# A change to a kernel

A Trainium2 kernel in raw Bass. Each change is traced through the code before it is run; then its result is given, and at the end why.

## The inputs

The reference program's inputs, by name, type and shape:

~~~text
L0_attn_x: float32 [1, 4096, 256]
L0_attn_Wqkv: float32 [256, 768]
L0_attn_bqkv: float32 [768]
L0_attn_gamma_q: float32 [256]
L0_attn_beta_q: float32 [256]
L0_attn_gamma_k: float32 [256]
L0_attn_beta_k: float32 [256]
L0_attn_Wo: float32 [256, 256]
L0_attn_bo: float32 [256]
L0_ffn_sg_w: float32 [512, 256]
L0_ffn_su_w: float32 [512, 256]
L0_ffn_sd_w: float32 [256, 512]
L0_ffn_router_w: float32 [8, 256]
L0_ffn_routing_bias: float32 [8]
L0_ffn_wg: float32 [8, 512, 256]
L0_ffn_wu: float32 [8, 512, 256]
L0_ffn_wd: float32 [8, 256, 512]
~~~

## The kernel

This version passes the check below. Parts that the changes do not touch are left out, as marked.

~~~python
from contextlib import ExitStack
import concourse.bass as bass
from concourse import mybir
ALU = mybir.AluOpType
ACT = mybir.ActivationFunctionType
AX_X = mybir.AxisListType.X
F32 = mybir.dt.float32
F32R = mybir.dt.float32r
I32 = mybir.dt.int32
P = 128
HEADS = 16
D = 16
# ... lines 13 to 18 stand in the diff
        self.round = it + d // buffers
        self.parity = d % buffers
        self.later = not isinstance(self.round, int) or self.round > 0
def wait(eng, sem, value):
# ... lines 23 to 29 stand in the diff
    E = ffn_w.shape[0] - 1
    I = ffn_w.shape[2] // (3 * halves)
    inner = I // P
    GU, DN = 2 * halves * I, inner * C
# ... lines 34 to 40 stand in the diff
    assert slot_tiles >= tiles * TOP_K + E - 1 and slot_tiles % 2 == 0 and tiles % 4 == 0
    assert 2 * E <= early - 2
# ... lines 43 to 48 stand in the diff
        def sem(name):
            return ctx.enter_context(nc.semaphore(name))
        psum = ctx.enter_context(nc.psum_tensor("psum", [P, 8, 512], F32))
        bank = [psum[:, n, :] for n in range(8)]
        qk_ps = qkT_ps = bank[0]
# ... lines 54 to 63 left out
        hT_ps = bank[3].rearrange("p (m t) -> p m t", m=inner)
        y_ps = bank[4][:, 0:C]
        ident = sb("ident", [P])
        ones = sb("ones", [P])
        before = sb("before", [P])
        eps_ln = sb("eps_ln", [1])
# ... lines 70 to 81 stand in the diff
        f_moments = sb("f_moments", [2, 4, 2])
        f_std = sb("f_std", [2, 4])
# ... lines 84 to 94 stand in the diff
        hT_sb = sb("hT_sb", [inner, P])
        y_sb = sb("y_sb", [2, C])
        add_sb = sb("add_sb", [2, C])
        with ExitStack() as place:
            shared_raw = sb("shared_raw", [2, CHUNK], stack=place)
        shared_lo = sb("shared_lo", [2, CHUNK], F32R)
        shared_hi = sb("shared_hi", [2, CHUNK], F32R)
        with ExitStack() as place:
# ... lines 103 to 163 left out
        max1, max2, first, p_sum, p_inv = (room(tiles) for _ in range(5))
        position_f = room(TOP_K, tiles)
# ... lines 166 to 169 left out
        with ExitStack() as place:
            own_sb = sb("own_sb", [2, 4, C], stack=place)
            got_sb = sb("got_sb", [2, TOP_K, 4, C], stack=place)
            out_sb = sb("out_sb", [2, 4, C], stack=place)
        with ExitStack() as place:
            raw = []
            for what in ("gate", "up"):
                sb(what + "_hi_place", [E * CHUNK], stack=place)
                raw.append(sb(what + "_raw", [E, CHUNK], stack=place))
# ... lines 179 to 194 stand in the diff
         av_done,
         den_done, inv_den_done, attn_done, state_ready, wo_mm, xb_done, res_done, ln_stats_done, ln_carry_done, ln_aggr_done,
# ... lines 197 to 204 stand in the diff
        send_loaded = [sem(f"send_loaded{b}") for b in range(2)]
        sent = [sem(f"sent{b}") for b in range(2)]
        in_loaded = [sem(f"in_loaded{b}") for b in range(2)]
# ... lines 208 to 214 stand in the diff
                  (bo_sb[:, :], bo.partition_broadcast(P)), (wo_sb[:, :, :], wo), (router_sb[:, :, :], router),
                  (router_bias_sb[:, :], router_bias.rearrange("(e n) -> e n", n=1))]
# ... lines 217 to 224 stand in the diff
        def row_tiles(dram, n, count):
            return dram.rearrange("(n j p) c -> n p j c", p=P, j=count)[bass.ds(n, 1)].rearrange("n p j c -> p (n j) c")
        def row_tile(dram, n):
            return dram.rearrange("(n p) c -> n p c", p=P)[bass.ds(n, 1), :, :].rearrange("n p c -> p (n c)")
        block = ctx.enter_context(nc.Block())
        @block.sync
        def _(sp):
            def load_xT(t, wait_free=True):
                if wait_free:
                    sp.wait_ge(v_mm, t.index - 1)
                sp.dma_start(xT_sb[:, t.parity, :, :], xT[bass.ds(t.index, 1)].rearrange("n p a t -> p (n a) t")
                             ).then_inc(xT_loaded[t.parity], 16)
            def load_x(t, wait_free=True):
                if wait_free:
                    sp.wait_ge(xb_done, t.index - 1)
                sp.dma_start(x_sb[:, t.parity, :], x[bass.ds(t.index, 1)].rearrange("n p c -> p (n c)")
                             ).then_inc(x_loaded[t.parity], 16)
            load_xT(Tile(0, 0), False)
            sp.dma_start(wqkv_sb[:, :, :], wqkv).then_inc(wqkv_loaded, 16)
            load_xT(Tile(0, 1), False)
            for dst, src in params:
                sp.dma_start(dst, src).then_inc(params_loaded, 16)
            load_x(Tile(0, 0), False)
            load_x(Tile(0, 1), False)
            with sp.Fori(1, tiles // 2) as it:
                for d in range(2):
                    load_xT(Tile(it, d))
                    load_x(Tile(it, d))
# ... lines 253 to 266 stand in the diff
            for n in range(2):
                load_in(Tile(0, n), x1_rows, n, False)
            for n in range(2):
                load_send(Tile(0, n))
                load_add(Tile(0, n), n, False)
                load_in(Tile(0, n + 2), x1_rows, n + 2)
            with sp.Fori(1, pairs // 2) as it:
                for d in range(2):
# ... lines 275 to 294 stand in the diff
                ahead, half = divmod(n - routed_end, 2)
                if ahead >= 1 and half == 0:
                    load_own(ahead - 1)
                load_add(Tile(0, n), n - slot_tiles)
                if n + 2 < ffn_tiles:
                    load_in(Tile(0, n + 2), x1_rows, n + 2 - slot_tiles)
            for q in range((tiles - early) // 2 - 1, quads):
                load_own(q)
        @block.gpsimd
        def _(pool):
            fills = [(ident, 0.0), (head_block, 1.0), (head_of_pair, 1.0), (causal, 1.0), (before, 1.0), (ones, 1.0)]
            for dst, value in fills:
                pool.memset(dst[:, :], value).then_inc(consts_set, 1)
            pool.wait_ge(consts_set, len(fills))
            blocks = head_block[:, :].rearrange("p (h d) -> p h d", d=D)
            def select(m, op, fill, base, pattern, by_row):
                pool.affine_select(out=m, in_=m, compare_op=op, fill=fill, base=base, pattern=pattern,
                                   channel_multiplier=by_row).then_inc(masks_set, 1)
# ... lines 313 to 316 left out
            pool.memset(v_pair[:, :, :, :], 0.0).then_inc(masks_set, 1)
            pool.wait_ge(masks_set, 5)
            select(blocks, ALU.is_ge, 0.0, D - 1, [[D, hpg], [0, D]], -1)
            pool.wait_ge(masks_set, 6)
            by_pair = head_block[:, :].rearrange("p (j r d) -> p r j d", r=2, d=D)
            pool.tensor_tensor(head_of_pair[:, :], by_pair[:, :, 0, 0], by_pair[:, :, 1, 0], ALU.add).then_inc(masks_set, 1)
            for j in range(2, hpg // 2):
                pool.wait_ge(masks_set, 5 + j)
                pool.tensor_tensor(head_of_pair[:, :], head_of_pair[:, :], by_pair[:, :, j, 0], ALU.add).then_inc(masks_set, 1)
            pool.iota(countdown[:, :], pattern=[[-1, E]], base=E, channel_multiplier=0,
# ... lines 327 to 332 stand in the diff
                i, b = t.index, t.parity
                pool.wait_ge(v_copied, i + 1)
                wait(pool, av_done, i - 1)
                pool.tensor_tensor(v_view(v_pair[:, b, :, :]), v_raw[:, :].rearrange("p (j r d) -> p j r d", r=2, d=D),
                                   bqkv_sb[:, 2 * C:3 * C].rearrange("p (j r d) -> p j r d", r=2, d=D),
                                   ALU.add).then_inc(v_ready, 1)
                for a in range(halves):
                    pool.wait_ge(ker_done, i * 4 + a + 1)
                    wait(pool, score_mm, i * 4 - 4)
                    pool.tensor_tensor(q_pair[:, b, a, :, :],
                                       kerT[:, b, a, :].unsqueeze(1).broadcast_to([P, 2, P]),
                                       head_of_pair[:, :].unsqueeze(2).broadcast_to([P, 2, P]),
                                       ALU.mult).then_inc(qexp_done, 1)
                pool.wait_ge(norm_done, i * 2 + 2)
                wait(pool, ktok_done, i - 1)
                pool.tensor_tensor(k_affine[:, b, :], qkn[:, b, C:2 * C], gk_sb[:, :], ALU.mult).then_inc(affine_done, 1)
                pool.wait_ge(affine_done, i * 2 + 1)
                pool.tensor_tensor(k_affine[:, b, :], k_affine[:, b, :], bk_sb[:, :], ALU.add).then_inc(affine_done, 1)
                pool.wait_ge(scan_done, i * 2 + 2)
                wait(pool, av_done, i - 1)
                pool.tensor_tensor(prod[:, b, :, :], kerT[:, b, 0:halves, :], ksumT[:, b, :, :],
                                   ALU.mult).then_inc(prod_done, 1)
                pool.wait_ge(x_loaded[b], t.round * 16 + 16)
                wait(pool, res_done, i - 1)
                pool.tensor_tensor(xb_sb[:, b, :], x_sb[:, b, :], bo_sb[:, :], ALU.add).then_inc(xb_done, 1)
            tile_side(Tile(0, 0))
            tile_side(Tile(0, 1))
            with pool.Fori(1, tiles // 2) as it:
                tile_side(Tile(it, 0))
                tile_side(Tile(it, 1))
            def carry(done, count):
                wait(pool, done, count)
                pool.tensor_tensor(turn[:, :], ones[:, 0:1], ones[:, 0:1], ALU.mult).then_inc(done, 1)
            def columns(x, u, count):
                return x[:, :, bass.ds(u.index * count, count)]
# ... lines 368 to 375 stand in the diff
                    for k in range(TOP_K):
                        pool.indirect_dma_start(
                            out=slot_rows, in_=send_sb[:, b, j, :], in_offset=None,
# ... lines 379 to 412 stand in the diff
                i, b = t.index, t.parity
                pe.wait_ge(xT_loaded[b], t.round * 16 + 16)
                wait(pe, ker_done, i * 4)
                for a in range(halves):
                    mm = pe.matmul(qk_ps, xT_sb[:, b, a, :], wqkv_sb[:, a, 0:2 * C], start=a == 0, stop=a == halves - 1)
                mm.then_inc(qk_mm, 1)
            def values(t):
                i, b = t.index, t.parity
                wait(pe, v_copied, i)
                wait(pe, logit_done, i - 2)
                for a in range(halves):
                    mm = pe.matmul(v_ps, xT_sb[:, b, a, :], wqkv_sb[:, a, 2 * C:3 * C], start=a == 0, stop=a == halves - 1)
                mm.then_inc(v_mm, 1)
# ... lines 426 to 431 left out
            def score(t):
                i, b = t.index, t.parity
                pe.wait_ge(ker_done, i * 4 + 4)
                for a in range(halves):
# ... lines 436 to 438 left out
                    for j in range(hpg // 2):
                        rows = slice(j * VH, (j + 1) * VH)
# ... lines 441 to 445 left out
            def attend(t):
# ... lines 447 to 451 left out
                for a in range(halves):
# ... lines 453 to 457 left out
                    for j in range(hpg // 2):
                        rows = slice(j * VH, (j + 1) * VH)
# ... lines 460 to 476 left out
            def project(t, after=None):
                i, b = t.index, t.parity
                if after:
                    pe.wait_ge(v_copied, after.index + 1)
# ... lines 481 to 512 left out
            pe.wait_ge(zero_set, 1)
            pe.matmul(bank[6][:, 0:halves * VH], zero_rows[:, 0:P], zero_rows[:, 0:halves * VH], start=True, stop=False,
                      skip_group_check=True)
            pe.wait_ge(wqkv_loaded, 16)
            qk(Tile(0, 0))
            values(Tile(0, 0))
            pe.wait_ge(masks_set, MASKS)
            pe.wait_ge(params_loaded, ALL_PARAMS)
# ... lines 521 to 536 left out
            def turn_in(t):
                i, b = t.index, t.parity
                pe.wait_ge(in_loaded[b], t.round * 16 + 16)
                wait(pe, in_lo_done, i)
                for a in range(halves):
                    mm = pe.transpose(inT_ps[:, a, :], in_sb[:, b, a * P:(a + 1) * P], ident[:, :])
                mm.then_inc(inT_mm, 1)
            def gate_up(t, e):
                i, b = t.index, t.parity
                pe.wait_ge(in_lo_done, i + 1)
                wait(pe, h_done, i)
                for which, dst in ((GATE, gate_ps), (UP, up_ps)):
# ... lines 549 to 552 left out
                    for a in range(halves):
                        words = slice(a * I, (a + 1) * I)
# ... lines 555 to 557 left out
                    mm.then_inc(gu_mm, 1)
            def turn_h(t):
                i = t.index
                pe.wait_ge(h_done, i + 1)
                wait(pe, hT_done, i)
                for m in range(inner):
                    mm = pe.transpose(hT_ps[:, m, :], h_sb[:, m * P:(m + 1) * P], ident[:, :])
                mm.then_inc(hT_mm, 1)
            def down(t, e):
                i = t.index
                pe.wait_ge(hT_done, i + 1)
                wait(pe, y_done, i)
# ... lines 570 to 573 left out
                mm.then_inc(y_mm, 1)
            def ffn_step(now, e=None, last=None, e_last=None, after=None):
                gate_up(now, e)
                if after:
                    turn_in(after)
                if last:
                    down(last, e_last() if callable(e_last) else e_last)
                turn_h(now)
            def own_step(it, d):
                ffn_step(Tile(it, d), None, Tile(it, d - 1), None, Tile(it, d + 1))
            pe.wait_ge(down_loaded, 16)
            pe.wait_ge(lo_done, 2)
# ... lines 586 to 589 left out
            pe.matmul(total_ps, ones[:, :], flat(member), start=True, stop=True).then_inc(total_mm, 1)
# ... lines 591 to 597 left out
            pe.wait_ge(lo_done, 2 * E + 2)
# ... lines 599 to 619 left out
        def _(act):
            act.dma_start(shared_raw[:, :, :], ffn_w[E, :, 0:GU].rearrange("p (w n) -> p w n", w=2)).then_inc(gu_loaded, 16)
            def split_hi(e, which):
                dst, src = (w[which][:, bass.ds(e, 1), :].rearrange("p e n -> p (e n)") for w in (high, raw))
                act.activation(dst, src, ACT.Copy).then_inc(hi_done, 1)
# ... lines 625 to 661 left out
            def x1_out(t):
                i, b = t.index, t.parity
                act.wait_ge(x1_done, i + 1)
                act.dma_start(row_tile(x1_rows, i), x1_sb[:, b, :]).then_inc(x1_stored[b], 16)
# ... lines 666 to 688 left out
            act.wait_ge(params_loaded, ALL_PARAMS)
# ... lines 690 to 695 left out
            act.wait_ge(gu_loaded, 16)
            for which in (GATE, UP):
                act.activation(shared_hi[:, which, :], shared_raw[:, which, :], ACT.Copy).then_inc(hi_done, 1)
            fill = slot_rows.rearrange("(n p r) c -> n p (r c)", p=P, r=ZERO_TILES)
            for n in range(ZERO_FILLS):
                act.dma_start(fill[n], zero_rows[:, :]).then_inc(zero_filled, 16)
            act.dma_start(down_sb[:, :, :], ffn_w[:, :, GU:].rearrange("e p n -> p e n")).then_inc(down_loaded, 16)
# ... lines 703 to 715 left out
            def load_expert(e):
                for which in (GATE, UP):
                    act.dma_start(raw[which][:, bass.ds(e, 1), :].rearrange("p e n -> p (e n)"),
                                  ffn_w[bass.ds(e, 1), :, which * CHUNK:(which + 1) * CHUNK].rearrange("e p n -> p (e n)")
                                  ).then_inc(gu_loaded, 16)
            act.wait_ge(state_ready, tiles + 1)
            load_expert(0)
            def copy_in(t):
                i, b = t.index, t.parity
                act.wait_ge(inT_mm, i + 1)
                wait(act, gu_mm, i * 2 - 2)
                act.activation(in_hi[:, b, :, :], inT_ps, ACT.Copy).then_inc(in_hi_done, 1)
            def silu(t):
                i = t.index
                act.wait_ge(gu_mm, i * 2 + 1)
                wait(act, hT_mm, i)
                act.activation(h_sb[:, :], gate_ps, ACT.Silu).then_inc(silu_done, 1)
            def copy_h(t):
                i = t.index
                act.wait_ge(hT_mm, i + 1)
                wait(act, y_mm, i)
                act.activation(hT_sb[:, :, :], hT_ps, ACT.Copy).then_inc(hT_done, 1)
            def copy_y(t):
                i, b = t.index, t.parity
# ... lines 740 to 749 stand in the diff
                    if load:
                        load_expert(t.round + 1)
                split_hi(t.round, t.parity)
            def ffn_step(now, after=None, last=None, n=None, routed=False, chunk=False, load=True, between=None):
                silu(now)
                if after:
                    copy_in(after)
                if between:
                    between()
# ... lines 759 to 766 stand in the diff
                act.wait_ge(f_aggr_done, q * 4 + 4)
                wait(act, f_inv_done, q - 1)
                act.activation(f_std[:, q % 2, :], f_moments[:, q % 2, :, 1], ACT.Sqrt,
                               bias=eps_ln[:, :]).then_inc(f_std_done, 1)
            def normalise_quad(q):
                b = q % 2
                act.wait_ge(f_shift_done, q + 1)
                wait(act, out_stored[b], q // 2 * 16)
                for j in range(4):
                    act.activation(out_sb[:, b, j, :], own_sb[:, b, j, :], ACT.Identity, scale=f_inv[:, b, j:j + 1],
                                   bias=f_shift[:, b, j:j + 1]).then_inc(out_done, 1)
            def store_quad(q):
                act.wait_ge(out_done, q * 4 + 4)
                act.dma_start(row_tiles(out, q, 4), out_sb[:, q % 2, :, :]).then_inc(out_stored[q % 2], 16)
# ... lines 781 to 783 left out
            ffn_step(Tile(0, 1), Tile(0, 2), Tile(0, 0), 0, chunk=True)
            ffn_step(Tile(0, 2), Tile(0, 3), Tile(0, 1), 1, chunk=True)
            with act.Fori(1, E - 2) as it:
                for d in (1, 2):
                    ffn_step(Tile(it, d), Tile(it, d + 1), Tile(it, d - 1), it * 2 + d - 1, chunk=True)
            for n in range(2 * E - 3, 2 * E):
                ffn_step(Tile(0, n), Tile(0, n + 1), Tile(0, n - 1), n - 1, chunk=True, load=False)
            for n in range(2 * E, early + 1):
# ... lines 792 to 798 stand in the diff
                between = None if q < 0 else (lambda: normalise_quad(q)) if half else (lambda: deviations(q))
                ffn_step(t, Tile(0, n + 1) if n + 1 < ffn_tiles else None, Tile(0, n - 1), n - 1 - slot_tiles,
# ... lines 801 to 807 stand in the diff
                store_quad(q)
            for b in range(2):
                act.wait_ge(out_stored[b], 16 * (quads // 2))
        @block.vector
        def _(dve):
            def split_lo(t):
                part_hi, part_lo, part_raw = (w[t.parity][:, bass.ds(t.round, 1), :].rearrange("p e n -> p (e n)")
                                              for w in (high, low, raw))
                dve.wait_ge(hi_done, t.index + 3)
                dve.tensor_tensor(part_lo, part_raw, part_hi.bitcast(F32), ALU.subtract).then_inc(lo_done, 1)
            def bias_qk(t):
# ... lines 819 to 821 left out
                dve.tensor_tensor(qk_sb[:, :], qk_ps, bqkv_sb[:, 0:2 * C], ALU.add).then_inc(qk_biased, 1)
# ... lines 823 to 826 left out
            def qk_moments(t):
                dve.wait_ge(stats_done, t.index * 2 + 2)
                wait(dve, qk_carry_done, t.index)
                dve.tensor_tensor(carried[:, 0:1], ones[:, 0:1], ones[:, 0:1], ALU.mult).then_inc(qk_carry_done, 1)
                for n in range(2):
                    dve.bn_aggr(moments[:, n, :], stats[:, n, :]).then_inc(aggr_done, 1)
            def qk_scales(t):
                i = t.index
                dve.wait_ge(std_done, i + 1)
                dve.tensor_scalar(std_eps[:, :], std[:, :], EPS_ATTN, None, ALU.add).then_inc(std_eps_done, 1)
# ... lines 837 to 839 left out
                dve.scalar_tensor_tensor(out=shift[:, :], in0=moments[:, :, 0], scalar=-1.0, in1=inv_std[:, :],
                                         op0=ALU.mult, op1=ALU.mult).then_inc(shift_done, 1)
            def mask(t, j):
# ... lines 843 to 845 left out
                dve.tensor_tensor(
                    scores[:, b, :, :].rearrange("p (a j r) t -> p j a r t", a=halves, r=2)[:, j],
                    score_ps[:, j, :].rearrange("p (a r t) -> p a r t", a=halves, r=2),
                    causal[:, :].unsqueeze(1).unsqueeze(1).broadcast_to([P, halves, 2, P]), ALU.mult).then_inc(mask_done, 1)
            def key_sums(t):
# ... lines 851 to 854 left out
                for a in range(halves):
                    dve.tensor_tensor_scan(ksumT[:, b, a, :], ones[:, :], kerT[:, b, halves + a, :],
                                           ksumT[:, 1 - b, a, P - 1:P], ALU.mult, ALU.add).then_inc(scan_done, 1)
            def attn_out(t):
# ... lines 859 to 864 left out
                dve.tensor_tensor(attnT[:, b, :, :], num_ps, inv_den[:, :, :], ALU.mult).then_inc(attn_done, 1)
            def add_state(t):
                i = t.index
                dve.wait_ge(av_done, i + 1)
                dve.tensor_tensor(state[:, :, :].rearrange("p a (r d) -> p a r d", d=D),
                                  state_ps.rearrange("p a (r d) -> p a r d", d=D),
                                  head_of_pair[:, :].unsqueeze(1).unsqueeze(3).broadcast_to([P, halves, 2, D]),
                                  ALU.mult).then_inc(state_ready, 1)
            def residual(t):
# ... lines 874 to 877 left out
                dve.tensor_tensor(res[:, :], wo_ps, xb_sb[:, b, :], ALU.add).then_inc(res_done, 1)
# ... lines 879 to 881 left out
            def x1_moments(t):
                dve.wait_ge(ln_stats_done, t.index + 1)
                wait(dve, ln_carry_done, t.index)
                dve.tensor_tensor(carried[:, 1:2], ones[:, 0:1], ones[:, 0:1], ALU.mult).then_inc(ln_carry_done, 1)
                dve.bn_aggr(ln_moments[:, :], ln_stats[:, :]).then_inc(ln_aggr_done, 1)
            def make_x1(t):
# ... lines 888 to 891 left out
                if not isinstance(t.round, int) or t.round > 0:
                    dve.wait_ge(x1_stored[b], t.round * 16)
                    dve.wait_ge(x1T_mm, i - 1)
                dve.tensor_scalar(x1_sb[:, b, :], res[:, :], ln_moments[:, 0:1], ln_inv[:, 0:1],
                                  ALU.subtract, ALU.mult).then_inc(x1_done, 1)
# ... lines 897 to 913 left out
            dve.memset(zero_rows[:, :], 0.0).then_inc(zero_set, 1)
# ... lines 915 to 919 left out
            dve.wait_ge(masks_set, MASKS)
            dve.wait_ge(params_loaded, ALL_PARAMS)
# ... lines 922 to 927 left out
            for which in (GATE, UP):
                dve.wait_ge(hi_done, which + 1)
                dve.tensor_tensor(shared_lo[:, which, :], shared_raw[:, which, :], shared_hi[:, which, :].bitcast(F32),
                                  ALU.subtract).then_inc(lo_done, 1)
# ... lines 932 to 959 left out
            dve.tensor_tensor(member, onehot1, onehot2, ALU.add).then_inc(member_done, 1)
            def low_in(t):
                i, b = t.index, t.parity
                dve.wait_ge(in_hi_done, i + 1)
                dve.tensor_tensor(in_lo[:, b, :, :], inT_ps, in_hi[:, b, :, :].bitcast(F32),
                                  ALU.subtract).then_inc(in_lo_done, 1)
            def hidden(t):
                i = t.index
                dve.wait_ge(silu_done, i + 1)
                dve.wait_ge(gu_mm, i * 2 + 2)
                dve.tensor_tensor(h_sb[:, :], up_ps, h_sb[:, :], ALU.mult).then_inc(h_done, 1)
            def sum_y(t, late):
                i, b = t.index, t.parity
                dve.wait_ge(y_mm, i + 1)
                dve.wait_ge(add_loaded[b], t.round * 16 + 16 - (slot_tiles // 2 * 16 if late else 0))
                if not isinstance(t.round, int) or t.round > 0:
# ... lines 976 to 985 stand in the diff
                    split_lo(now)
            low_in(Tile(0, 0))
            ffn_step(Tile(0, 0), Tile(0, 1), chunk=True)
            link(dve.tensor_tensor(p_sum, max1, max2, ALU.add))
            link(dve.reciprocal(p_inv, p_sum))
            link(dve.tensor_tensor(weight[:, 0, :], max1, p_inv, ALU.mult))
            link(dve.tensor_tensor(weight[:, 1, :], max2, p_inv, ALU.mult))
# ... lines 993 to 1003 left out
            link(dve.tensor_scalar(slot_base, slot_base, float(P), None, ALU.mult))
            link(dve.tensor_tensor(position, running_by_expert.rearrange("p e i -> p i e"),
                                   totals_by_expert.rearrange("p e i -> p i e"), ALU.subtract))
            link(dve.tensor_tensor(position, position, over_tiles(slot_base), ALU.add))
            link(dve.tensor_tensor(position, rank_ps.rearrange("p (i e) -> p i e", e=E), position, ALU.add))
            for k, onehot in enumerate((onehot1, onehot2)):
# ... lines 1010 to 1015 stand in the diff
            link(dve.tensor_reduce(expert_f, expert_cmp, AX_X, ALU.add))
            dve.tensor_scalar(expert_i[:, :], expert_f, float(E - 1), None, ALU.min).then_inc(experts_done, 1)
            ffn_step(Tile(0, 1), Tile(0, 2), Tile(0, 0), EARLY, chunk=True)
            ffn_step(Tile(0, 2), Tile(0, 3), Tile(0, 1), EARLY, chunk=True)
            with dve.Fori(1, E - 1) as it:
                for d in (1, 2):
                    ffn_step(Tile(it, d), Tile(it, d + 1), Tile(it, d - 1), EARLY, chunk=True)
# ... lines 1023 to 1037 stand in the diff
                            dve.wait_ge(mix_done, q * 8 + half * 4 + j % 2 + 1)
                        dve.scalar_tensor_tensor(out=own_sb[:, b, j, :], in0=got_sb[:, b, k, j, :],
                                                 scalar=weight_sb[:, b, k, j:j + 1], in1=own_sb[:, b, j, :],
                                                 op0=ALU.mult, op1=ALU.add).then_inc(mix_done, 1)
                wait(dve, f_aggr_done, q * 4)
                for j in (2 * half, 2 * half + 1):
                    dve.wait_ge(mix_done, q * 8 + half * 4 + 3 + j % 2)
                    dve.bn_stats(f_stats[:, j, :], own_sb[:, b, j, :]).then_inc(f_stats_done, 1)
            def quad_moments(q):
                dve.wait_ge(f_stats_done, q * 4 + 4)
                wait(dve, f_shift_done, q - 1)
                for j in range(4):
                    dve.bn_aggr(f_moments[:, q % 2, j, :], f_stats[:, j, :]).then_inc(f_aggr_done, 1)
            def quad_scales(q):
                b = q % 2
                dve.wait_ge(f_std_done, q + 1)
                wait(dve, out_done, q * 4 - 4)
                dve.reciprocal(f_inv[:, b, :], f_std[:, b, :]).then_inc(f_inv_done, 1)
                dve.wait_ge(f_inv_done, q + 1)
                dve.scalar_tensor_tensor(out=f_shift[:, b, :], in0=f_moments[:, b, :, 0], scalar=-1.0,
                                         in1=f_inv[:, b, :], op0=ALU.mult, op1=ALU.mult).then_inc(f_shift_done, 1)
# ... lines 1059 to 1073 left out
def kernel(L0_attn_x, L0_attn_Wqkv, L0_attn_bqkv, L0_attn_gamma_q, L0_attn_beta_q, L0_attn_gamma_k,
# ... lines 1075 to 1080 left out
    B, T, C = x.shape
    tiles, halves = B * T // P, C // P
    E = L0_ffn_wg.shape[0]
    slot_tiles = tiles * TOP_K + E
# ... lines 1085 to 1088 left out
    rows = x.reshape(tiles, P, C)
    columns = [np.asarray(v).reshape(halves, P).T
               for v in (L0_attn_gamma_q, L0_attn_gamma_k, L0_attn_beta_q, L0_attn_beta_k)]
    arrays = {
# ... lines 1093 to 1103 left out
        "ffn_w": np.stack([expert_rows(L0_ffn_wg[e], L0_ffn_wu[e], L0_ffn_wd[e]) for e in range(E)]
                          + [expert_rows(L0_ffn_sg_w, L0_ffn_su_w, L0_ffn_sd_w)]),
    }
    arrays = {name: np.ascontiguousarray(a) for name, a in arrays.items()}
# ... lines 1108 to 1115 stand in the diff
~~~

## The check

Each version is built for the chip and then run in the instruction-level simulator with its race detector on. The run must end, and the outputs must be finite and agree with the reference within bounds. A version can fail by a data race, a semaphore race, a deadlock, NaN or inf, wrong values, a read of memory that it has not written, or a refusal by the build. The simulator fills memory that was never written with NaN and refuses most reads of bytes that still belong to an earlier tile.

## Change 1, to the kernel above

~~~diff
--- before.py
+++ after.py
@@ -13,6 +13,7 @@
 EPS_LN = 1e-5
 EPS_ATTN = 1e-6
 TOP_K = 2
+EARLY_MORE = 4
 class Tile:
     def __init__(self, it, d, buffers=2):
         self.index = it * buffers + d
@@ -23,7 +24,7 @@
     if not isinstance(value, int) or value > 0:
         eng.wait_ge(sem, value)
 def post_ln_block(nc, xT, x, wqkv, bqkv, gb_cols, gk_row, bk_row, wo, bo, router, router_bias, ffn_w,
-                  out, x1_rows, sum_rows, slot_rows, slot_y):
+                  out, x1_rows, sum_rows, slot_rows, routed_y):
     tiles, _, C = x.shape
     halves = C // P
     hpg = P // D
@@ -34,7 +35,7 @@
     CHUNK = GU // 2
     slot_tiles = slot_rows.shape[0] // P
     ffn_tiles = tiles + slot_tiles
-    early = tiles // 2 + 2
+    early = tiles // 2 + EARLY_MORE
     routed_end = early + slot_tiles
     pairs = tiles // 2
     quads = tiles // 4
@@ -43,6 +44,8 @@
     TE = tiles * E
     VH = 2 * D
     VB = 3 * VH
+    ROW = C + 2
+    FIRST_RESULT = slot_tiles * P + 1
     with ExitStack() as ctx:
         def sb(name, shape, dt=F32, stack=ctx, partitions=P):
             return stack.enter_context(nc.sbuf_tensor(name, [partitions, *shape], dt))
@@ -70,12 +73,19 @@
         eps_attn = sb("eps_attn", [1])
         countdown = sb("countdown", [E])
         slot_number = sb("slot_number", [slot_tiles])
+        words = sb("words", [2, tiles])
+        expected = sb("expected", [2, slot_tiles])
+        value_if = sb("value_if", [2, slot_tiles])
         router_bias_sb = sb("router_bias_sb", [1], partitions=E)
         weight = sb("weight", [TOP_K, tiles])
         position_i = sb("position_i", [TOP_K, tiles], I32)
         expert_i = sb("expert_i", [slot_tiles], I32, partitions=1)
-        index_sb = sb("index_sb", [2, TOP_K, 4], I32)
+        index_sb = sb("index_sb", [2, TOP_K, 2], I32)
         weight_sb = sb("weight_sb", [2, TOP_K, 4])
+        back_eq = sb("back_eq", [2])
+        back_add = sb("back_add", [2])
+        back_row = sb("back_row", [2])
+        back_index = sb("back_index", [2], I32)
         turn = sb("turn", [1])
         carried = sb("carried", [2])
         f_stats = sb("f_stats", [4, 6])
@@ -84,11 +94,11 @@
         f_inv = sb("f_inv", [2, 4])
         f_shift = sb("f_shift", [2, 4])
         down_sb = sb("down_sb", [E + 1, DN])
-        send_sb = sb("send_sb", [2, 2, C])
+        send_sb = sb("send_sb", [2, 2, ROW])
         with ExitStack() as place:
-            ZERO_TILES = 12
-            zero_rows = sb("zero_rows", [ZERO_TILES * C], stack=place)
-        in_sb = sb("in_sb", [2, C])
+            ZERO_TILES = 9
+            zero_rows = sb("zero_rows", [ZERO_TILES * ROW], stack=place)
+        in_sb = sb("in_sb", [2, ROW])
         in_hi = sb("in_hi", [2, halves, P], F32R)
         in_lo = sb("in_lo", [2, halves, P], F32R)
         h_sb = sb("h_sb", [I])
@@ -179,16 +189,16 @@
         gate_hi, gate_lo, up_hi, up_lo = (sb(name, [E, CHUNK], F32R) for name in ("gate_hi", "gate_lo", "up_hi", "up_lo"))
         high, low = (gate_hi, up_hi), (gate_lo, up_lo)
         GATE, UP = 0, 1
-        names = """consts_set masks_set wqkv_loaded params_loaded gu_loaded zero_set zero_filled down_loaded hi_done lo_done
+        names = """consts_set masks_set tables_set wqkv_loaded params_loaded gu_loaded zero_set zero_filled down_loaded hi_done lo_done
             qk_mm v_mm qk_biased v_copied v_ready stats_done qk_carry_done aggr_done std_done std_eps_done inv_std_done shift_done norm_done
             qkT_mm ker_done qexp_done scan_done prod_done affine_done ktok_done score_mm mask_done num_mm av_done
             den_done inv_den_done attn_done state_ready wo_mm xb_done res_done ln_stats_done ln_carry_done ln_aggr_done
             ln_std_done ln_inv_done x1_done x1T_mm x1T_done logit_mm logit_done
             eps_set sums_zeroed logitsT_mm probs_done route member_done rank_mm total_mm position_done experts_done
-            index_set turn_done inT_mm in_hi_done in_lo_done gu_mm silu_done h_done hT_mm hT_done y_mm y_done
-            gather_set f_turn_done mix_done f_stats_done f_aggr_done f_std_done f_inv_done f_shift_done out_done"""
+            index_set words_set turn_done back_cmp_done back_add_done back_row_done back_set y_turn_done inT_mm in_hi_done in_lo_done gu_mm silu_done h_done hT_mm hT_done y_mm y_done
+            weights_set mix_done f_stats_done f_aggr_done f_std_done f_inv_done f_shift_done out_done"""
         s = {n: sem(n) for n in names.split()}
-        (consts_set, masks_set, wqkv_loaded, params_loaded, gu_loaded, zero_set, zero_filled, down_loaded, hi_done, lo_done,
+        (consts_set, masks_set, tables_set, wqkv_loaded, params_loaded, gu_loaded, zero_set, zero_filled, down_loaded, hi_done, lo_done,
          qk_mm, v_mm, qk_biased, v_copied, v_ready, stats_done, qk_carry_done, aggr_done, std_done, std_eps_done, inv_std_done, shift_done,
          norm_done,
          qkT_mm, ker_done, qexp_done, scan_done, prod_done, affine_done, ktok_done, score_mm, mask_done, num_mm,
@@ -197,8 +207,8 @@
          ln_std_done, ln_inv_done, x1_done, x1T_mm, x1T_done, logit_mm, logit_done,
          eps_set, sums_zeroed, logitsT_mm, probs_done, route, member_done, rank_mm, total_mm, position_done,
          experts_done,
-         index_set, turn_done, inT_mm, in_hi_done, in_lo_done, gu_mm, silu_done, h_done, hT_mm, hT_done, y_mm, y_done,
-         gather_set, f_turn_done, mix_done, f_stats_done, f_aggr_done, f_std_done, f_inv_done, f_shift_done, out_done) = s.values()
+         index_set, words_set, turn_done, back_cmp_done, back_add_done, back_row_done, back_set, y_turn_done, inT_mm, in_hi_done, in_lo_done, gu_mm, silu_done, h_done, hT_mm, hT_done, y_mm, y_done,
+         weights_set, mix_done, f_stats_done, f_aggr_done, f_std_done, f_inv_done, f_shift_done, out_done) = s.values()
         xT_loaded = [sem(f"xT_loaded{b}") for b in range(2)]
         x_loaded = [sem(f"x_loaded{b}") for b in range(2)]
         x1_stored = [sem(f"x1_stored{b}") for b in range(2)]
@@ -208,7 +218,6 @@
         add_loaded = [sem(f"add_loaded{b}") for b in range(2)]
         y_stored = [sem(f"y_stored{b}") for b in range(2)]
         own_loaded = [sem(f"own_loaded{b}") for b in range(2)]
-        gathered = [sem(f"gathered{b}") for b in range(2)]
         out_stored = [sem(f"out_stored{b}") for b in range(2)]
         params = [(gb_sb[:, :, :], gb_cols), (bqkv_sb[:, :], bqkv.partition_broadcast(P)),
                   (gk_sb[:, :], gk_row.partition_broadcast(P)), (bk_sb[:, :], bk_row.partition_broadcast(P)),
@@ -217,8 +226,9 @@
         ALL_PARAMS = 16 * len(params)
         ZERO_FILLS = slot_tiles // ZERO_TILES
         assert ZERO_FILLS * ZERO_TILES == slot_tiles
-        MASKS = 11
-        GOT = 16 * 4 * TOP_K
+        MASKS = 11 + 2
+        GOT = 16 * (1 + TOP_K)
+        TABLES = 3
         SENT = 16 * 2 * TOP_K
         def v_view(ap):
             return ap.rearrange("p j (r c) -> p j r c", r=2)[:, :, :, 0:D]
@@ -253,14 +263,19 @@
             def load_in(t, rows, n, wait_free=True):
                 if wait_free:
                     sp.wait_ge(inT_mm, t.index - 1)
-                sp.dma_start(in_sb[:, t.parity, :], row_tile(rows, n)).then_inc(in_loaded[t.parity], 16)
+                sp.dma_start(in_sb[:, t.parity, 0:C], row_tile(rows, n)).then_inc(in_loaded[t.parity], 16)
+            def load_slots(t):
+                if isinstance(t.index, int):
+                    sp.wait_ge(inT_mm, t.index - 1)
+                wait(sp, back_row_done, t.index - 1 - early)
+                sp.dma_start(in_sb[:, t.parity, :], row_tile(slot_rows, t.index - early)).then_inc(in_loaded[t.parity], 16)
             def load_add(t, n, wait_free=True):
                 if wait_free:
                     sp.wait_ge(y_done, t.index - 1)
                 sp.dma_start(add_sb[:, t.parity, :], row_tile(x1_rows, n)).then_inc(add_loaded[t.parity], 16)
             def load_send(u):
                 wait(sp, sent[u.parity], u.round * SENT)
-                sp.dma_start(send_sb[:, u.parity, :, :], row_tiles(x1_rows, u.index, 2)).then_inc(send_loaded[u.parity], 16)
+                sp.dma_start(send_sb[:, u.parity, :, 0:C], row_tiles(x1_rows, u.index, 2)).then_inc(send_loaded[u.parity], 16)
             for b in range(2):
                 sp.wait_ge(x1_stored[b], 16 * (tiles // 2))
             sp.wait_ge(zero_filled, 16 * ZERO_FILLS)
@@ -275,20 +290,26 @@
                     load_send(Tile(it, d))
                     load_add(Tile(it, d), Tile(it, d).index)
                     load_in(Tile(it, d + 2), x1_rows, Tile(it, d + 2).index)
-            assert early == pairs + 2
             for n in range(pairs, early):
                 load_add(Tile(0, n), n)
+                if n + 2 < early:
+                    load_in(Tile(0, n + 2), x1_rows, n + 2)
             for b in range(2):
                 sp.wait_ge(sent[b], SENT * (pairs // 2))
-            with sp.Fori(early // 2, routed_end // 2) as it:
+            for n in range(early, early + 2):
+                load_slots(Tile(0, n))
+            with sp.Fori(early // 2 + 1, routed_end // 2) as it:
                 for d in range(2):
-                    t = Tile(it, d)
-                    load_in(t, slot_rows, t.index - early)
+                    load_slots(Tile(it, d))
             def load_own(q):
                 wait(sp, out_done, q * 4 - 4)
                 for b in range(2):
                     sp.wait_ge(y_stored[b], (q * 2 + 2 + slot_tiles // 2) * 16)
                 sp.dma_start(own_sb[:, q % 2, :, :], row_tiles(sum_rows, q, 4)).then_inc(own_loaded[q % 2], 16)
+                wait(sp, mix_done, q * 8 - 8)
+                for k in range(TOP_K):
+                    results = routed_y[FIRST_RESULT + k * tiles * P:FIRST_RESULT + (k + 1) * tiles * P, :]
+                    sp.dma_start(got_sb[:, q % 2, k, :, :], row_tiles(results, q, 4)).then_inc(own_loaded[q % 2], 16)
             for n in range(routed_end, routed_end + 2):
                 load_in(Tile(0, n), x1_rows, n - slot_tiles)
             for n in range(routed_end, ffn_tiles):
@@ -327,6 +348,14 @@
                       allow_small_or_imprecise_dtypes=True).then_inc(masks_set, 1)
             pool.iota(slot_number[:, :], pattern=[[1, slot_tiles]], base=0, channel_multiplier=0,
                       allow_small_or_imprecise_dtypes=True).then_inc(masks_set, 1)
+            pool.iota(expected[:, 0, :], pattern=[[P, slot_tiles]], base=1, channel_multiplier=1,
+                      allow_small_or_imprecise_dtypes=True).then_inc(masks_set, 1)
+            pool.iota(value_if[:, 1, :], pattern=[[P, slot_tiles]], base=1, channel_multiplier=1,
+                      allow_small_or_imprecise_dtypes=True).then_inc(masks_set, 1)
+            pool.memset(expected[:, 1, :], 0.0).then_inc(tables_set, 1)
+            pool.memset(value_if[:, 0, :], float(tiles * P)).then_inc(tables_set, 1)
+            pool.iota(words[:, 1, :], pattern=[[P, tiles]], base=FIRST_RESULT, channel_multiplier=1,
+                      allow_small_or_imprecise_dtypes=True).then_inc(tables_set, 1)
             pool.wait_ge(masks_set, MASKS)
             pool.wait_ge(params_loaded, ALL_PARAMS)
             def tile_side(t):
@@ -368,8 +397,10 @@
             def send(u):
                 i, b = u.index, u.parity
                 wait(pool, sent[b], u.round * SENT)
-                pool.tensor_copy(index_sb[:, b, :, 0:2], columns(position_i, u, 2)).then_inc(index_set, 1)
+                pool.tensor_copy(index_sb[:, b, :, :], columns(position_i, u, 2)).then_inc(index_set, 1)
+                pool.tensor_copy(send_sb[:, b, :, C:ROW].rearrange("p j w -> p w j"), columns(words, u, 2)).then_inc(words_set, 1)
                 pool.wait_ge(index_set, i + 1)
+                pool.wait_ge(words_set, i + 1)
                 pool.wait_ge(send_loaded[b], u.round * 16 + 16)
                 carry(turn_done, i)
                 for j in range(2):
@@ -379,34 +410,32 @@
                             out_offset=bass.IndirectOffsetOnAxis(ap=index_sb[:, b, k, j:j + 1], axis=0)
                         ).then_inc(sent[b], 16)
             pool.wait_ge(zero_filled, 16 * ZERO_FILLS)
-            pool.wait_ge(position_done, 1)
+            pool.wait_ge(tables_set, TABLES)
+            pool.wait_ge(position_done, 2)
             for n in range(2):
                 send(Tile(0, n))
             with pool.Fori(1, pairs // 2) as it:
                 for d in range(2):
                     send(Tile(it, d))
-            def fetch(u):
-                i, b = u.index, u.parity
-                wait(pool, mix_done, i * 8 - 8)
-                pool.tensor_copy(index_sb[:, b, :, :], columns(position_i, u, 4)).then_inc(gather_set, 1)
-                pool.tensor_copy(weight_sb[:, b, :, :], columns(weight, u, 4)).then_inc(gather_set, 1)
-                pool.wait_ge(gather_set, i * 2 + 2)
-                carry(f_turn_done, i)
-                for j in range(4):
-                    for k in range(TOP_K):
-                        pool.indirect_dma_start(
-                            out=got_sb[:, b, k, j, :], out_offset=None, in_=slot_y,
-                            in_offset=bass.IndirectOffsetOnAxis(ap=index_sb[:, b, k, j:j + 1], axis=0)
-                        ).then_inc(gathered[b], 16)
-            for b in range(2):
-                pool.wait_ge(sent[b], SENT * (pairs // 2))
-            for b in range(2):
-                pool.wait_ge(y_stored[b], 16 * (routed_end // 2))
-            for n in range(2):
-                fetch(Tile(0, n))
-            with pool.Fori(1, quads // 2) as it:
+            def send_back(t):
+                m, b = t.index - early, t.parity
+                pool.wait_ge(back_row_done, m + 1)
+                pool.wait_ge(y_stored[b], t.round * 16)
+                pool.tensor_tensor(back_index[:, b:b + 1], back_row[:, b:b + 1], ones[:, 0:1], ALU.mult).then_inc(back_set, 1)
+                pool.wait_ge(back_set, m + 1)
+                pool.wait_ge(y_done, t.index + 1)
+                carry(y_turn_done, m)
+                pool.indirect_dma_start(
+                    out=routed_y, in_=y_sb[:, b, :], in_offset=None,
+                    out_offset=bass.IndirectOffsetOnAxis(ap=back_index[:, b:b + 1], axis=0)).then_inc(y_stored[b], 16)
+            for n in range(early, early + 2):
+                send_back(Tile(0, n))
+            with pool.Fori(early // 2 + 1, routed_end // 2) as it:
                 for d in range(2):
-                    fetch(Tile(it, d))
+                    send_back(Tile(it, d))
+            for q in range(quads):
+                wait(pool, mix_done, q * 8 - 8)
+                pool.tensor_copy(weight_sb[:, q % 2, :, :], weight[:, :, q * 4:q * 4 + 4]).then_inc(weights_set, 1)
         @block.tensor
         def _(pe):
             def qk(t):
@@ -740,10 +769,10 @@
                 act.wait_ge(y_mm, i + 1)
                 act.wait_ge(y_stored[b], t.round * 16)
                 act.activation(y_sb[:, b, :], y_ps, ACT.Copy).then_inc(y_done, 1)
-            def store_y(t, rows, n):
+            def store_y(t, n):
                 i, b = t.index, t.parity
                 act.wait_ge(y_done, i + 1)
-                act.dma_start(row_tile(rows, n), y_sb[:, b, :]).then_inc(y_stored[b], 16)
+                act.dma_start(row_tile(sum_rows, n), y_sb[:, b, :]).then_inc(y_stored[b], 16)
             def split_hi_chunk(t, load=True):
                 if t.parity == 0:
                     act.wait_ge(gu_loaded, t.round * 32 + 48)
@@ -759,8 +788,8 @@
                 if last and routed:
                     copy_y(last)
                 copy_h(now)
-                if last:
-                    store_y(last, slot_y if routed else sum_rows, n)
+                if last and not routed:
+                    store_y(last, n)
                 if chunk:
                     split_hi_chunk(now, load)
             def deviations(q):
@@ -792,7 +821,7 @@
                 ffn_step(Tile(0, n), Tile(0, n + 1), Tile(0, n - 1), n - 1)
             with act.Fori(early // 2, routed_end // 2) as it:
                 for d in (1, 2):
-                    ffn_step(Tile(it, d), Tile(it, d + 1), Tile(it, d - 1), it * 2 + d - 1 - early, routed=True)
+                    ffn_step(Tile(it, d), Tile(it, d + 1), Tile(it, d - 1), routed=True)
             for n in range(routed_end + 1, ffn_tiles):
                 t = Tile(0, n)
                 q, half = (n - routed_end) // 2 - 2, (n - routed_end) % 2
@@ -801,7 +830,7 @@
                          between=between)
                 if q >= 0 and half:
                     store_quad(q)
-            store_y(Tile(0, n), sum_rows, n - slot_tiles)
+            store_y(Tile(0, n), n - slot_tiles)
             for q in range((tiles - early) // 2 - 2, quads):
                 deviations(q)
                 normalise_quad(q)
@@ -976,10 +1005,27 @@
                     dve.wait_ge(y_stored[b], t.round * 16)
                 dve.tensor_tensor(y_sb[:, b, :], y_ps, add_sb[:, b, :], ALU.add).then_inc(y_done, 1)
             EARLY, ROUTED, LATE = range(3)
-            def ffn_step(now, after=None, last=None, last_in=ROUTED, chunk=False):
+            def find_back(t):
+                m, b = t.index - early, t.parity
+                def slot_column(x):
+                    return x[:, :, bass.ds(m, 1)].rearrange("p w n -> p (w n)")
+                dve.wait_ge(in_loaded[b], t.round * 16 + 16)
+                wait(dve, back_add_done, m)
+                dve.tensor_tensor(back_eq[:, :], in_sb[:, b, C:ROW], slot_column(expected), ALU.is_equal
+                                  ).then_inc(back_cmp_done, 1)
+                dve.wait_ge(back_cmp_done, m + 1)
+                wait(dve, back_row_done, m)
+                dve.tensor_tensor(back_add[:, :], back_eq[:, :], slot_column(value_if), ALU.mult).then_inc(back_add_done, 1)
+                dve.wait_ge(back_add_done, m + 1)
+                wait(dve, back_set, m - 1)
+                dve.scalar_tensor_tensor(out=back_row[:, b:b + 1], in0=back_add[:, 0:1], scalar=back_add[:, 1:2],
+                                         in1=in_sb[:, b, C + 1:ROW], op0=ALU.add, op1=ALU.add).then_inc(back_row_done, 1)
+            def ffn_step(now, after=None, last=None, last_in=ROUTED, chunk=False, routed_after=False):
                 hidden(now)
                 if after:
                     low_in(after)
+                if routed_after:
+                    find_back(after)
                 if last and last_in != ROUTED:
                     sum_y(last, last_in == LATE)
                 if chunk:
@@ -1010,6 +1056,7 @@
                 link(dve.tensor_tensor(picked, position, onehot, ALU.mult))
                 link(dve.tensor_reduce(position_f[:, k, :], picked, AX_X, ALU.add))
             dve.tensor_copy(position_i[:, :, :], position_f).then_inc(position_done, 1)
+            dve.tensor_scalar(words[:, 0, :], position_f[:, 1, :], 1.0, None, ALU.add).then_inc(position_done, 1)
             link(dve.tensor_tensor(expert_cmp,
                                    slot_number[0:1, :].unsqueeze(2).broadcast_to([1, slot_tiles, E]),
                                    tile_end[0:1, :].unsqueeze(1).broadcast_to([1, slot_tiles, E]), ALU.is_ge))
@@ -1023,15 +1070,18 @@
             n = 2 * E - 1
             ffn_step(Tile(0, n), Tile(0, n + 1), Tile(0, n - 1), EARLY, chunk=True)
             for n in range(2 * E, early + 1):
-                ffn_step(Tile(0, n), Tile(0, n + 1), Tile(0, n - 1), EARLY)
-            with dve.Fori(early // 2, routed_end // 2) as it:
+                ffn_step(Tile(0, n), Tile(0, n + 1), Tile(0, n - 1), EARLY, routed_after=n + 1 >= early)
+            for n in (early + 1, early + 2):
+                ffn_step(Tile(0, n), Tile(0, n + 1), Tile(0, n - 1), ROUTED, routed_after=True)
+            with dve.Fori(early // 2 + 1, routed_end // 2 - 1) as it:
                 for d in (1, 2):
-                    ffn_step(Tile(it, d), Tile(it, d + 1), Tile(it, d - 1), ROUTED)
+                    ffn_step(Tile(it, d), Tile(it, d + 1), Tile(it, d - 1), ROUTED, routed_after=True)
+            for n in (routed_end - 1, routed_end):
+                ffn_step(Tile(0, n), Tile(0, n + 1), Tile(0, n - 1), ROUTED)
             def mix(q, half):
                 b = q % 2
-                dve.wait_ge(gathered[b], q // 2 * GOT + GOT)
-                dve.wait_ge(own_loaded[b], q // 2 * 16 + 16)
-                dve.wait_ge(gather_set, q * 2 + 2)
+                dve.wait_ge(own_loaded[b], q // 2 * GOT + GOT)
+                dve.wait_ge(weights_set, q + 1)
                 for k in range(TOP_K):
                     for j in (2 * half, 2 * half + 1):
                         if k:
@@ -1108,8 +1158,10 @@
     nc = bacc.Bacc("TRN2", target_bir_lowering=False, num_devices=1)
     ins = {name: nc.dram_tensor(name, a.shape, F32, kind="ExternalInput").ap() for name, a in arrays.items()}
     out = nc.dram_tensor("out", (tiles * P, C), F32, kind="ExternalOutput").ap()
-    inner = {name: nc.dram_tensor(name, (n * P, C), F32, kind="Internal").ap()
-             for name, n in (("x1_rows", tiles), ("sum_rows", tiles), ("slot_rows", slot_tiles), ("slot_y", slot_tiles))}
+    inner = {name: nc.dram_tensor(name, (rows, width), F32, kind="Internal").ap()
+             for name, rows, width in (("x1_rows", tiles * P, C), ("sum_rows", tiles * P, C),
+                                       ("slot_rows", slot_tiles * P, C + 2),
+                                       ("routed_y", slot_tiles * P + 1 + TOP_K * tiles * P, C))}
     post_ln_block(nc, **ins, out=out, **inner)
     got = run_bass_kernel_spmd(nc, [arrays], core_ids=[0])
     return got.results[0]["out"].reshape(B, T, C)
~~~

### Trace

1. The diff in order, with HEADS*D = 256 = C and halves = 2. The sizes tiles = 32, E = 8 fit the asserts and are used below as an example: slot_tiles = 72, pairs = 16, quads = 8.
 - `early` moves from 18 to 20, so routed_end = 92 and ffn_tiles = 104.
 - `ROW` = 258, and `FIRST_RESULT` = 9217.
 - New tiles: `words`, `expected`, `value_if`, `back_*`. `index_sb` shrinks; `send_sb` and `in_sb` widen. `zero_rows` is 9*258 words.
 - Semaphores: `gathered`, `gather_set`, `f_turn_done` go; `tables_set`, `words_set`, `back_*`, `y_turn_done`, `weights_set` come. MASKS = 13, GOT = 48.
 - SP: `load_slots`, new prefetch, `load_own` now also loads `got_sb` from `routed_y`.
 - Pool: five table fills, words in `send`, `send_back` replaces `fetch`, then weight copies.
 - ACT: routed stores dropped. DVE: `find_back`, `words[:, 0, :]`, loops split, `mix` waits changed. DRAM: `slot_rows` is wider, `routed_y` is new.

2. Shapes. Zero fill: 72/9 = 8 fills, and 9*258 words per partition match `(r c)`. `send_sb[:, b, :, C:ROW]` viewed as p w j is [P,2,2], as is `columns(words, u, 2)`. `routed_y` has 9216+1+8192 rows. SBUF grows by 64+144+144 words plus small tiles, near 1.5 KB; the total cannot be formed from the printed lines.

3. Does the return row come out right? Slot row r = 128m+p has expected (r+1, 0). A k=1 row carries (r+1, 9217+token): the first compare gives 1, times 4096, so the row is 9217+4096+token. A k=0 row carries another slot's number, so it is 9217+token. A zero row carries (0,0): the second compare gives 1, times r+1, so the row is r+1, in 1..9216. All rows are distinct, within range and below 2^24, so fp32 is exact.

4. Are the tables ready? `expected[:, 1, :]` and `value_if[:, 0, :]` count on `tables_set`, which DVE never waits on. Pool waits `tables_set, TABLES` before the first send; SP waits all `sent` before `load_slots`; DVE waits `in_loaded`. That chain orders them. `words[:, 0, :]` is covered by `position_done, 2`, and its copy by `words_set`. The iota halves of `expected` and `value_if` fall under MASKS.

5. SP prefetch. The Fori ends with load_in of 17; n = 16, 17 load 18, 19; n = 18, 19 only load adds. The next loads are 20 and 21, then Fori 11..45 gives 22..91. For t = 20 SP waits inT_mm 19; for t = 21, 20. In the loop there is no inT_mm wait. For t = 22 it needs `back_row_done` 1, that is find_back(20), which DVE issues after low_in(20), which waited in_hi_done 21, which ACT gave after inT_mm 21. The missing wait is implied, and the word columns are free too.

6. DVE trips. n = 16..20 EARLY, with find_back for 20 and 21; n = 21, 22 find 22 and 23; Fori 11..44 covers n = 23..90 and finds up to 91; n = 91, 92 find none. All 72 are found once. Scratch: back_eq waits back_add_done m, back_add waits back_row_done m, back_row[b] waits back_set m-1, which is the read of m-2. The same-engine reads have their waits m+1.

7. Can the engines wait in a circle? find_back(t) is in DVE step t-1 and needs send_back(t-2) to have set its index; Pool reaches it after y_done of t-3, which ACT gives in step t-2, needing only earlier DVE work. copy_y(t) needs scatter t-2, which needs back_row from step t-3. For t = 20 the pool waits y_stored[0] >= 160, which tile 18's store gives in ACT step 19. No circle.

8. y_sb and y_stored. Scatter t waits y_stored[b] >= round*16, then adds 16; the next same-parity writer waits for it. Tile 92 sum_y waits 46*16. The index buffer is reused only after that same wait. `carry(y_turn_done, 0)` has no wait of its own, but `pool.wait_ge(back_set, m + 1)` comes just before it, on a Pool instruction issued after all sends.

9. `fetch` also removed `pool.wait_ge(y_stored[b], 16 * (routed_end // 2))`, that is 736. Who replaces it for reads of `routed_y`? `load_own(0)` waits (0+2+36)*16 = 608. It is issued at n = 94, after load_add(93) waited y_done 92 and load_in(95) waited inT_mm 94. y_done 92 means copy_y(90) and copy_y(91) ran, hence y_stored 720 on both parities: scatters up to tile 89 have landed. Scatters 90 and 91 may be in flight. sum_y(92), which would wait 736, is not required.

10. Which bytes do those two write? They are slots m = 70 and 71. Used tiles are at most floor((8192+8*127)/128) = 71, so m = 71 is always empty and m = 70 is used only with nearly worst padding. Empty rows go to r+1, up to 9216, while the read starts at 9217. So the missing order touches no common byte unless padding is extreme. load_own(1) comes at n = 96 after load_add(95) waited y_done 94, which implies 736 on both parities. The gap is q = 0 only.

11. Would a check by whole tensor see it? Four scatters per `send` write `slot_rows` without waits between them, in the passing code too. That is consistent with tracking by row, though same-queue treatment could also explain it; the printed lines do not decide.

12. got_sb placement. own_sb and got_sb overlay the expert weights. y_done 92 needs down(91), and PE has read the weights of gate_up(91) before it; later tiles use the shared ones. in_sb over zero_rows follows `zero_filled`.

13. Tail. load_own adds 16+32 = 48 = GOT per quad; got reuse waits mix_done q*8-8, exactly quads up to q-2. weight_sb has the same wait, and `mix` waits weights_set q+1. For q = 2 at n = 98, the out_done 4 wait was already stronger. load_own covers 0..4, then 5..7. DVE's tail calls are left out.

14. Legality. is_equal, mult and scalar_tensor_tensor have SBUF operands from partition 0; the int32 index is written from an fp32 product on Pool. Plain loads are on SP and indirect scatters on Pool, as the Trainium skill's DMA page assigns them.

15. Weighing. The only found weakness is the short wait of load_own(0), which with ordinary routing meets only dummy rows. The riskiest new access is that read; nothing orders it fully, but the r+1 dummy mapping keeps bytes apart. The forecast is a pass, with a data race as the main alternative.

Verdict before the run: it passes the check (chance of passing: 66 in 100).

### Result

The version was refused by the build.

~~~text
AssertionError: tensor_tensor on nc.gpsimd: an integer mult needs in0, in1 and out of one dtype, got dt.float32, dt.float32 and dt.int32 (neuron-cc: NCC_EBIR028 "Integer TensorTensor operation mult requires matching dtypes for all operands"); convert first, or use nc.vector.tensor_tensor
  line 1165, in kernel: post_ln_block(nc, **ins, out=out, **inner)
  line 324, in post_ln_block: @block.gpsimd
  line 432, in _: send_back(Tile(0, n))
  line 424, in send_back: pool.tensor_tensor(back_index[:, b:b + 1], back_row[:, b:b + 1], ones[:, 0:1], ALU.mult).then_inc(back_set, 1)
~~~

## Trying a fix

The build stops at line 424, in `send_back`, reached from its first call at line 432. The refused instruction is the `pool.tensor_tensor` with `ALU.mult` that the change added: `back_row` and `ones` are made by `sb` with its default F32, while `back_index` is I32. An integer output makes this an integer mult on `nc.gpsimd`, and such a mult needs one dtype for in0, in1 and out. Step 14 of the trace passed the fp32 product into int32 as legal. The multiply by one only converts the row number. A repair must convert without arithmetic and keep `back_set` and its order. A `pool.tensor_copy` at the same place does that, so the waits of DVE on `back_set` still hold. The other printed Pool `tensor_tensor` lines name no I32 tile, and the copy into `index_sb` is I32 to I32.

~~~diff
--- before.py
+++ after.py
@@ -422,5 +422,5 @@
                 pool.wait_ge(back_row_done, m + 1)
                 pool.wait_ge(y_stored[b], t.round * 16)
-                pool.tensor_tensor(back_index[:, b:b + 1], back_row[:, b:b + 1], ones[:, 0:1], ALU.mult).then_inc(back_set, 1)
+                pool.tensor_copy(back_index[:, b:b + 1], back_row[:, b:b + 1]).then_inc(back_set, 1)
                 pool.wait_ge(back_set, m + 1)
                 pool.wait_ge(y_done, t.index + 1)
~~~

The copy has one input and no arithmetic operation, so the refused dtype rule has nothing to act on. Row numbers are whole and below 2^24, so the conversion is exact. Counts, waits and space are unchanged. Two risks remain: Pool's copy may not convert F32 to I32 as the printed DVE copy into `position_i` does, and the refusal may hide a later fault, above all the short wait of `load_own(0)` beside the last two scatters. A pass is somewhat more likely. Chance of passing: 66 in 100.

The patched version stopped with an error in the simulator.

~~~text
RuntimeError: Attempt to update semaphore #202 y_stored0 in software dma but it must start at 0 and instead its value is 160
~~~

### A second try, on top of the first

The first fault is gone: Pool's copy was built, and the run now shows a fault that the refusal hid. The message names `y_stored0` at 160 when a software DMA first updates it. `store_y` raises that semaphore from the ACT queue, and tiles 0, 2 to 18 make ten stores of 16, which is 160. The line of the change that raises `y_stored[b]` from Pool's `indirect_dma_start` then meets a count that is not 0. The Trainium skill's page on DMA asks for a dedicated semaphore that is 0 at first DMA use. The scatters need their own pair, and every wait on the joint count must be split. That covers `send_back`, `copy_y`, `sum_y` and `load_own`. Per parity the early stores reach `early * 8` and the scatters `slot_tiles * 8`; the late stores continue the first count.

~~~diff
--- before.py
+++ after.py
@@ -218,4 +218,5 @@
         add_loaded = [sem(f"add_loaded{b}") for b in range(2)]
         y_stored = [sem(f"y_stored{b}") for b in range(2)]
+        returned = [sem(f"returned{b}") for b in range(2)]
         own_loaded = [sem(f"own_loaded{b}") for b in range(2)]
         out_stored = [sem(f"out_stored{b}") for b in range(2)]
@@ -305,5 +306,6 @@
                 wait(sp, out_done, q * 4 - 4)
                 for b in range(2):
-                    sp.wait_ge(y_stored[b], (q * 2 + 2 + slot_tiles // 2) * 16)
+                    sp.wait_ge(y_stored[b], (q * 2 + 2) * 16)
+                    sp.wait_ge(returned[b], slot_tiles * 8)
                 sp.dma_start(own_sb[:, q % 2, :, :], row_tiles(sum_rows, q, 4)).then_inc(own_loaded[q % 2], 16)
                 wait(sp, mix_done, q * 8 - 8)
@@ -421,5 +423,5 @@
                 m, b = t.index - early, t.parity
                 pool.wait_ge(back_row_done, m + 1)
-                pool.wait_ge(y_stored[b], t.round * 16)
+                wait(pool, returned[b], t.round * 16 - early * 8)
                 pool.tensor_copy(back_index[:, b:b + 1], back_row[:, b:b + 1]).then_inc(back_set, 1)
                 pool.wait_ge(back_set, m + 1)
@@ -428,5 +430,5 @@
                 pool.indirect_dma_start(
                     out=routed_y, in_=y_sb[:, b, :], in_offset=None,
-                    out_offset=bass.IndirectOffsetOnAxis(ap=back_index[:, b:b + 1], axis=0)).then_inc(y_stored[b], 16)
+                    out_offset=bass.IndirectOffsetOnAxis(ap=back_index[:, b:b + 1], axis=0)).then_inc(returned[b], 16)
             for n in range(early, early + 2):
                 send_back(Tile(0, n))
@@ -768,5 +770,6 @@
                 i, b = t.index, t.parity
                 act.wait_ge(y_mm, i + 1)
-                act.wait_ge(y_stored[b], t.round * 16)
+                act.wait_ge(y_stored[b], early * 8)
+                wait(act, returned[b], t.round * 16 - early * 8)
                 act.activation(y_sb[:, b, :], y_ps, ACT.Copy).then_inc(y_done, 1)
             def store_y(t, n):
@@ -820,5 +823,7 @@
             for n in range(2 * E, early + 1):
                 ffn_step(Tile(0, n), Tile(0, n + 1), Tile(0, n - 1), n - 1)
-            with act.Fori(early // 2, routed_end // 2) as it:
+            for n in (early + 1, early + 2):
+                ffn_step(Tile(0, n), Tile(0, n + 1), Tile(0, n - 1), routed=True)
+            with act.Fori(early // 2 + 1, routed_end // 2) as it:
                 for d in (1, 2):
                     ffn_step(Tile(it, d), Tile(it, d + 1), Tile(it, d - 1), routed=True)
@@ -1003,5 +1008,7 @@
                 dve.wait_ge(add_loaded[b], t.round * 16 + 16 - (slot_tiles // 2 * 16 if late else 0))
                 if not isinstance(t.round, int) or t.round > 0:
-                    dve.wait_ge(y_stored[b], t.round * 16)
+                    dve.wait_ge(y_stored[b], t.round * 16 - (slot_tiles * 8 if late else 0))
+                if late:
+                    dve.wait_ge(returned[b], slot_tiles * 8)
                 dve.tensor_tensor(y_sb[:, b, :], y_ps, add_sb[:, b, :], ALU.add).then_inc(y_done, 1)
             EARLY, ROUTED, LATE = range(3)
~~~

Only Pool's scatters raise `returned`, so it is 0 at their first use. Each writer of `y_sb` still waits for the store or scatter that read it. Peeling two ACT steps keeps a zero count out of a loop register. `load_own(0)` now waits for all scatters, which closes the short wait of step 9, and nothing they need comes from SP after it. Two more semaphores are taken. A wrong value or race that the stop hid remains possible. Chance of passing: 77 in 100.

The patched version passed the check.

The run confirms both repairs together: the copy was built, and with `returned` the version passed; it was not run on a chip. The patch cures both faults. Its longer wait in `load_own` also closes the gap of step 9, which no run tested alone, and gives up the overlap of that read with the last scatters. The first try's "must convert without arithmetic" is too strict: the message also allows `nc.vector.tensor_tensor`.

## Why change 1 failed

The dtype rule comes from the message, which names NCC_EBIR028. The Trainium skill's GPSIMD page describes an exact 32-bit integer add with all operands of one dtype. Before the change `fetch` moved I32 positions into the I32 `index_sb` with `tensor_copy`, and no printed Pool mult had an integer output.

The run of the first try showed a second rule: a semaphore that a software DMA raises has to be 0 at its first such update. Before the change only plain DMAs raised `y_stored`, while Pool's indirect DMAs raised `sent` and `gathered`.

On a chip. The build refuses this version, so no program exists and nothing reaches a chip.

The trace in hindsight. Step 14 went wrong. It noted that "the int32 index is written from an fp32 product on Pool" and listed this as legal, without asking whether a Pool `tensor_tensor` may mix dtypes. The neighbouring code converts or moves indices with `tensor_copy`: `dve.tensor_copy(position_i[:, :, :], position_f)`, and on Pool into `index_sb`.

Step 8 checked the `y_stored` counts but did not ask whether ACT stores and Pool scatters may raise one semaphore. The first try's run showed that they may not when the stores come first.

The weakness in steps 9 and 10 recounts correctly: 608 is waited for where 736 would be the full count. No run named it.

To carry over. When a change adds a Pool `tensor_tensor` whose output is an integer tile, write down the dtype of in0, in1 and out from their declarations; for a mult this builder refuses a mix. A multiply by ones used as a float-to-int conversion falls under that rule. When a change moves a DMA to the Pool queue, check also that its semaphore is still 0 at the first such DMA.
